# A change to a kernel

A Trainium2 kernel in raw Bass. Each change is traced through the code before it is run; then its result is given, and at the end why.

## The kernel

This version passes the check below. Parts that the changes do not touch are left out, as marked.

~~~python
from contextlib import ExitStack
import concourse.bass as bass
from concourse import mybir
F32 = mybir.dt.float32
F32R = mybir.dt.float32r
BF16 = mybir.dt.bfloat16
I32 = mybir.dt.int32
ALU = mybir.AluOpType
ACT = mybir.ActivationFunctionType
AX = mybir.AxisListType.X
P = 128
NEG = -1.0e30
def decoder_layer(nc, x, ctx_in, Wr, br, Wk, bk, Wv, bv, Wg, bg, Wo, bo, ln_g, ln_b,
                  maa_k, maa_v, maa_r, maa_g, time_decay, time_faaaa, Wq, Wkv, Wout,
                  router_w, w_gate, w_up, w_down, sw_gate, sw_up, sw_down, shared_gate_w, out):
    B, T, C = x.shape
    H = time_decay.shape[0]
    N = C // H
    L = ctx_in.shape[2]
    XH = 16
    XD = C // XH
    E, _, I = w_gate.shape
    SI = sw_gate.shape[1]
    KC = C // P
    GB = 4
    NG = B // GB
    GT = GB * T
    HT = GT // 2
    NR = E * I
    NF = NR + SI
    FB = -(-NF // P)
    FP = FB * P
    FN = 2 * FB
    TICKS = FN + 4
    LN_EPS = 1e-5
    GN_EPS = 1e-5 * 64
    assert T == P and KC == 2 and GT == 512 and N == 8 and XD == 16 and NF - (FB - 1) * P == 64
    es = ExitStack()
    with es:
        def sb(name, shape, dt):
            return es.enter_context(nc.sbuf_tensor(name, shape, dt))
        def sb_with_view(name, view, shape):
            at = -(-nc.sbuf_base // 32) * 32
            t = sb(name, shape, F32R)
            return t, nc.alloc_sbuf_tensor_at(view, shape, F32, offset=at)
        def sem(name):
            return es.enter_context(nc.semaphore(name))
        ident = sb("ident", [P, P], F32)
# ... lines 49 to 68 left out
        BR, BK, BG, LNG, LNB, MR, MK, MV, MG = range(9)
# ... lines 70 to 79 left out
        CWS = 3
# ... lines 81 to 89 left out
        A = sb("A", [P, 10240], F32)
# ... lines 91 to 93 left out
        XX = A[:, 2048:3072].rearrange("p (k b t) -> p k b t", k=KC, b=GB)
        vt = tokx
        gact = A[:, 3072:4096].rearrange("p (k n) -> p k n", k=KC)
        VW = 4 * N
# ... lines 98 to 102 left out
        cwT = A[0:E + 1, R2 + 3080:R2 + 3080 + GT]
# ... lines 104 to 106 left out
        QT = GT // 2
        ysb = rT
        def y_part_of(e):
            return A[:, e * QT:(e + 1) * QT]
# ... lines 111 to 120 left out
        S = sb("S", [P, 400], F32)
        taken = [0]
        def small(n, w):
            taken[0] += n * w
            return S[:, taken[0] - n * w:taken[0]].rearrange("p (n w) -> p n w", n=n)
# ... lines 126 to 129 left out
        cw = small(GB, E + 1)
# ... lines 131 to 139 left out
        cwD = nc.dram_tensor("cw_rows", (NG, E + 1, GT), F32, kind="Internal").ap()
        PSB = es.enter_context(nc.psum_tensor("bank", [P, 8, 512], F32))
        PS = [PSB[:, i, :] for i in range(8)]
# ... lines 143 to 180 left out
        xm_ready = sem("xm_ready")
# ... lines 182 to 232 left out
        cw_turned = sem("cw_turned")
        cwT_ready = sem("cwT_ready")
        cw_out = sem("cw_out")
        cwb_in = [sem(f"cwb_in{s}") for s in range(CWS)]
# ... lines 237 to 245 left out
        R_EXP = 14
        R_STEPS = 20
        GN_STEPS = 12
        CONSTS = 2 + 1 + 3 + 1 + 3 * GB + 2 + 2 + E + 1 + 3 + 3
        block = es.enter_context(nc.Block())
        sq = [Wr, Wk, Wv, Wg, None, Wo, Wq, Wout, None]
        W_V, W_KV, W_RT = 2, 4, 8
# ... lines 253 to 257 left out
        W_BANK = [0, 1, 5, 6, 7, 0, 1, 5, 6]
        W_EARLY = 4
        def taken_by_act(n):
            return n + 1 if n < W_V else n
        wd = w_down.rearrange("e i h -> (e i) h")
        RB = NR // P
        SB = SI // P
        FW = [(wGh, wGl, rawG, 0), (wGh, wGl, rawG, 1), (wUh, wUl, rawU, 0), (wUh, wUl, rawU, 1)]
        FD = [(0, 6), (6, RB), (RB, RB + SB)]
        NFW = len(FW) + len(FD) + 1
        def split_part(n, pool_side):
            if n < 4:
                hi, lo, raw, k = FW[n]
                w = slice(FCUT, NF) if pool_side else slice(0, FCUT)
                return hi[:, k, w], lo[:, k, w], raw[:, k, w]
            if n < 7:
                j0, j1 = FD[n - 4]
                cut = j0 + 2 * (j1 - j0) // 3
                w = slice(cut, j1) if pool_side else slice(j0, cut)
                return wDh[:, w, :], wDl[:, w, :], rawD[:, w, :]
            return wDh[0:64, FB - 1, :], wDl[0:64, FB - 1, :], rawD[0:64, FB - 1, :]
        FCUT = 2 * NF // 3
        def split_hi(n):
            if n < 4:
                hi, lo, raw, k = FW[n]
                return hi[:, k, 0:NF], raw[:, k, 0:NF]
            if n < 7:
                j0, j1 = FD[n - 4]
                return wDh[:, j0:j1, :], rawD[:, j0:j1, :]
            return wDh[0:64, FB - 1, :], rawD[0:64, FB - 1, :]
        F_LANDED = [32, 64, 96, 128, 144, 160, 176, 192]
        def expert_rows(j):
            cuts = sorted({j * P, min((j + 1) * P, NF)} | {n * I for n in range(1, E + 1) if j * P < n * I < (j + 1) * P})
            return [(a - j * P, b - j * P, min(a // I, E)) for a, b in zip(cuts, cuts[1:])]
        CW_DMAS = [len(expert_rows(n % FB)) for n in range(FN)]
        def cwb_landed(g, n):
            c = g * FN + n
            return 16 * sum(CW_DMAS[m % FN] for m in range(c % CWS, c + 1, CWS))
        POINTS = ["n0", "n1", "n2", "n3", "n4"] + [f"x{b}{p}" for b in range(GB) for p in "abc"] + ["r0"]
        COUNT = dict(n0=1, n1=2, n2=3, n3=4, n4=1, r0=3)
        for b in range(GB):
            for p in "abc":
                COUNT[f"x{b}{p}"] = 2
        LAST = dict(COUNT, x0a=1, x1a=1, x2a=1, r0=6)
        assert sum(COUNT.values()) == sum(LAST.values()) == TICKS
        def ticks_at(g, point):
            count = LAST if g == NG - 1 else COUNT
            first = sum(count[p] for p in POINTS[:POINTS.index(point)])
            return range(first, first + count[point])
        FIRST_PIECE = POINTS.index("x0a")
        def piece_at(point):
            n = POINTS.index(point) - FIRST_PIECE
            return n if 0 <= n < NFW else None
        @block.sync
        def _(sp):
# ... lines 313 to 334 left out
            for (j0, j1), src in zip(FD, (wd, wd, sw_down)):
                s0 = (j0 - (RB if j0 >= RB else 0)) * P
                sp.dma_start(rawD[:, j0:j1, :], src[s0:s0 + (j1 - j0) * P, :].rearrange("(j p) c -> p j c", p=P)).then_inc(f_in, 16)
            sp.dma_start(rawD[0:64, FB - 1, :], sw_down[SB * P:SI, :]).then_inc(f_in, 16)
            def ffn_tick(f, n):
                c = f * FN + n
                if n < FN:
                    if c >= CWS:
                        sp.wait_ge(h_scaled, c - CWS + 1)
                    for a, b, e in expert_rows(n % FB):
                        hs = slice((n // FB) * HT, (n // FB + 1) * HT)
                        sp.dma_start(cwb[a:b, c % CWS, :], cwD[f, e, hs].partition_broadcast(b - a)).then_inc(cwb_in[c % CWS], 16)
                for half, when in ((0, FB + 5), (1, TICKS - 1)):
                    if n == when:
                        sp.wait_ge(x3_ready, f * 2 + half + 1)
                        bs = slice(f * GB + 2 * half, f * GB + 2 * half + 2)
                        sp.dma_start(out[bs].rearrange("b t c -> t b c"), res[:, f % 2, 2 * half:2 * half + 2, :]).then_inc(out_done, 16)
            def point(g, name):
                if g:
                    for n in ticks_at(g, name):
                        ffn_tick(g - 1, n)
            for g in range(NG):
                sp.wait_ge(ctx_turned, g)
                sp.dma_start(cx[:], ctx_in[g * GB:(g + 1) * GB].rearrange("b t c -> t b c")).then_inc(ctx_arrived, 16)
                if g >= 2:
                    sp.wait_ge(out_done, 32 * (g - 1))
                sp.dma_start(res[:, g % 2], x[g * GB:(g + 1) * GB].rearrange("b t c -> t b c")).then_inc(xres_in, 16)
                for name in ("n0", "n1", "n2", "n3", "n4"):
                    point(g, name)
                if g + 1 < NG:
                    sp.wait_ge(vpad_ready, g * 8 + 8)
                    sp.wait_ge(y_part, g * 8 + 8)
                    sp.dma_start(tokx, x[(g + 1) * GB:(g + 2) * GB].rearrange("b t c -> t b c")).then_inc(x_in, 16)
                for b in range(GB):
                    for p in "abc":
                        point(g, f"x{b}{p}")
                point(g, "r0")
                sp.wait_ge(cwT_ready, g + 1)
                sp.dma_start(cwD[g], cwT).then_inc(cw_out, 16)
                sp.wait_ge(cw_out, 16 * (g + 1))
            for n in range(TICKS):
                ffn_tick(NG - 1, n)
            sp.wait_ge(out_done, 32 * NG)
        @block.gpsimd
        def _(pool):
            done = [0]
            def made(ins):
                done[0] += 1
                ins.then_inc(consts, 1)
                pool.wait_ge(consts, done[0])
# ... lines 385 to 397 left out
            headvar_made = done[0]
            def layer_rstd(s, g):
                i = 0 if s == 0 else 1
                pool.wait_ge(ln_mean[s], g * 4 + 4)
                pool.tensor_scalar(ve[:, i, :], mv[:, i, :, 1], LN_EPS, None, ALU.add).then_inc(ln_var[s], 1)
                pool.wait_ge(ln_var[s], g + 1)
                pool.tensor_tensor(rstd[:, i, :], ve[:, i, :], mhalf[:], ALU.pow).then_inc(ln_rstd[s], 1)
            layer_rstd(0, 0)
            def zero_edge(g):
                if g:
                    pool.wait_ge(o_part, g * 4)
                pool.memset(xnT[:, :, :, 0:1], 0.0).then_inc(edge_zero, 1)
# ... lines 410 to 415 left out
            def receptance(g, u):
                m, b = u // 4, u % 4
                if b == 0:
                    pool.wait_ge(r_ready, g * 2 + m + 1)
                if u == 0:
                    pool.wait_ge(mask_cols, 1)
                    if g:
                        pool.wait_ge(xn_turned[2], g * 4)
                if u >= 2:
                    pool.wait_ge(s_ready, g * 32 + 4 * (u - 1))
                pool.tensor_tensor(rbd[:, u % 2, :, :], rT[:, m, b * T:(b + 1) * T].unsqueeze(1).to_broadcast([P, 4, T]),
                                   mcol[:].unsqueeze(2).to_broadcast([P, 4, T]), ALU.mult).then_inc(rbd_ready, 1)
# ... lines 428 to 456 left out
            for t in (wDh, wDl):
                pool.memset(t[64:P, FB - 1, :].bitcast(F32), 0.0).then_inc(pads, 1)
            pool.wait_ge(pads, 6)
            def ffn_tick(f, n):
                if 2 <= n <= FN + 1:
                    c = f * FN + n - 2
                    pool.wait_ge(h_hi, c + 1)
                    pool.tensor_tensor(hT[:, c % 2, 1, :], hb[:, c % 2, :], hT[:, c % 2, 0, :].bitcast(F32),
                                       ALU.subtract).then_inc(h_lo, 1)
                if 1 <= n <= FN:
                    c = f * FN + n - 1
                    pool.wait_ge(gu_used, c + 1)
                    pool.wait_ge(cwb_in[c % CWS], cwb_landed(f, n - 1))
                    pool.tensor_tensor(hb[:, c % 2, :], hb[:, c % 2, :], cwb[:, c % CWS, :], ALU.mult).then_inc(h_scaled, 1)
            def point(g, name):
                if g:
                    for n in ticks_at(g, name):
                        ffn_tick(g - 1, n)
                elif piece_at(name) is not None and piece_at(name) < NFW - 1:
                    n = piece_at(name)
                    pool.wait_ge(f_hi, n + 1)
                    hi, lo, raw = split_part(n, True)
                    pool.tensor_tensor(lo, raw, hi.bitcast(F32), ALU.subtract).then_inc(f_lo[1], 1)
            for g in range(NG):
# ... lines 481 to 488 left out
                pool.tensor_tensor(res[:, g % 2], res[:, g % 2], boB[:].unsqueeze(1).to_broadcast([P, GB, C]), ALU.add).then_inc(xbo_ready, 1)
                point(g, "n1")
                point(g, "n2")
                layer_rstd(1, g)
                point(g, "n3")
                point(g, "n4")
                for b in range(GB):
                    point(g, f"x{b}a")
                    point(g, f"x{b}b")
                    if b == 1 and g + 1 < NG:
                        layer_rstd(0, g + 1)
                    for i in range(4):
                        pool.wait_ge(p_exp, g * 16 + 4 * b + i + 1)
                        e3 = pex[:, i, :].rearrange("p (h t) -> p h t", h=4)
                        pool.affine_select(out=e3, in_=e3, compare_op=ALU.is_ge, fill=0.0, base=0,
                                           pattern=[[0, 4], [1, T]], channel_multiplier=-1).then_inc(p_ready, 1)
                    point(g, f"x{b}c")
                point(g, "r0")
                layer_rstd(2, g)
                if g + 1 < NG:
                    zero_edge(g + 1)
                    receptance(g + 1, 0)
                    receptance(g + 1, 1)
            for n in range(TICKS):
                ffn_tick(NG - 1, n)
        @block.scalar
        def _(act):
# ... lines 516 to 520 left out
            def take_weight(n, dst):
                act.wait_ge(w_tp, n + 1)
                act.activation(dst, PS[W_BANK[n]][:, :].rearrange("p (i o) -> p i o", i=KC), ACT.Copy).then_inc(w_taken, 1)
            take_weight(0, wA[:, 0])
            take_weight(1, wA[:, 1])
            take_weight(3, wA[:, 3])
            def mixed_input(g):
                act.wait_ge(xn_turned[0], g * 4 + 4)
                act.wait_ge(edge_zero, g + 1)
                act.activation(xnT[:, 0, :, 1:T + 1], PS[2][:, :].rearrange("p (b t) -> p b t", b=GB), ACT.Copy).then_inc(xnT_act, 1)
            def take_rk(g):
                if g == 0:
                    act.wait_ge(row_in, 16 * 8)
                for m in range(2):
                    act.wait_ge(proj_done, g * 8 + m + 1)
                    act.activation(rT[:, m, :], PS[4 if m == 0 else 2][:, :], ACT.Identity, bias=cols[:, BR, m:m + 1]).then_inc(r_ready, 1)
                for m in range(2):
                    act.wait_ge(proj_done, g * 8 + 2 + m + 1)
                    act.activation(kT[:, m, :], PS[3 + m][:, :], ACT.Identity, bias=cols[:, BK, m:m + 1]).then_inc(k_ready, 1)
            def take_g(g):
                for m in range(2):
                    act.wait_ge(proj_done, g * 8 + 6 + m + 1)
                    act.activation(gact[:, m, :], PS[4 if m == 0 else 2][:, :], ACT.Silu, bias=cols[:, BG, m:m + 1]).then_inc(g_ready, 1)
            def pad_v(g, u):
                half, b = u // 4, u % 4
                if u == 0:
                    act.wait_ge(v_ready, g * 2 + 2)
                    if g == 0:
                        act.wait_ge(consts, 2 + 4 + 1)
                if u >= 2:
                    act.wait_ge(y_part, g * 8 + u - 1)
                act.activation(vpad[:, u % 2, :].rearrange("p (h n) -> p h n", n=VW)[:, :, 0:N],
                               vt[:, b, half * P:(half + 1) * P].rearrange("p (h n) -> p h n", n=N), ACT.Copy).then_inc(vpad_ready, 1)
            def take_y(g, e):
                act.wait_ge(y_part, g * 8 + 2 * (e + 1))
                if e:
                    act.wait_ge(var_done, g * 4 + e)
                act.activation(y_part_of(e), PS[4 + e % 2][:, 0:QT], ACT.Copy).then_inc(y_copied, 1)
                act.activation(y_sq, PS[4 + e % 2][:, 0:QT], ACT.Square).then_inc(y_squared, 1)
            def ffn_tick(f, n):
                if 2 <= n <= FN + 1:
                    c = f * FN + n - 2
                    act.wait_ge(h_scaled, c + 1)
                    if c >= 2:
                        act.wait_ge(down_done, c - 1)
                    act.activation(hT[:, c % 2, 0, :], hb[:, c % 2, :], ACT.Copy).then_inc(h_hi, 1)
                if 1 <= n <= FN:
                    c = f * FN + n - 1
                    act.wait_ge(gu_ready, c + 1)
                    if c >= 2:
                        act.wait_ge(h_lo, c - 1)
                    act.activation(hb[:, c % 2, :], PS[5 + c % 2][:, 0:HT], ACT.Silu).then_inc(silu_done, 1)
            def point(g, name):
                if g:
                    for n in ticks_at(g, name):
                        ffn_tick(g - 1, n)
                elif piece_at(name) is not None:
                    n = piece_at(name)
                    act.wait_ge(f_in, F_LANDED[n])
                    if n == 4:
                        act.wait_ge(w_tp, 9)
                    hi, raw = split_hi(n)
                    act.activation(hi, raw, ACT.Copy).then_inc(f_hi, 1)
            mixed_input(0)
            for n in range(2):
# ... lines 586 to 590 left out
            act.wait_ge(w_tp, W_KV + 1)
            act.activation(wK[:], PS[W_BANK[W_KV]][0:L, :], ACT.Copy).then_inc(w_taken, 1)
            take_weight(5, wO[:])
            take_weight(6, wX[:, 0])
            take_weight(7, wX[:, 1])
            act.wait_ge(w_tp, W_RT + 1)
            act.activation(wRh[:], PS[W_BANK[W_RT]][:, 0:KC * (E + 2)].rearrange("p (k e) -> p k e", k=KC), ACT.Copy).then_inc(w_taken, 1)
            for g in range(NG):
                pad_v(g, 0)
# ... lines 600 to 605 left out
                act.wait_ge(ctx_turned, g + 1)
                act.activation(cT, PS[0][0:L, :], ACT.Copy).then_inc(cT_ready, 1)
                point(g, "n0")
                for m in range(2):
# ... lines 610 to 612 left out
                    for w in range(2):
                        act.activation(kbd[:, m, w, :], PS[1 + m][:, :], ACT.Copy, scale=xcol[:, w:w + 1]).then_inc(kbd_ready, 1)
                point(g, "n1")
                point(g, "n2")
                point(g, "n3")
                act.wait_ge(xn_turned[1], g * 4 + 4)
                act.activation(xT1[:, 0, :], PS[1][:, :], ACT.Copy).then_inc(xT1_act, 1)
                point(g, "n4")
                for m in range(2):
                    act.wait_ge(qp_ready, g * 2 + m + 1)
                    act.activation(qT[:, m, :], PS[3 + m][:, :], ACT.Copy, scale=float(XD) ** -0.5).then_inc(q_ready, 1)
                for b in range(GB):
                    point(g, f"x{b}a")
                    act.wait_ge(nm_turned, g * 4 + b + 1)
                    if g == 0 and b == 0:
                        act.wait_ge(consts, CONSTS)
                    act.activation(nmT[0:2 * XH, :], PS[0].bitcast(BF16)[0:2 * XH, 0:P], ACT.Copy).then_inc(nmT_ready, 1)
                    point(g, f"x{b}b")
                    for i in range(4):
                        act.wait_ge(t_ready, g * 16 + 4 * b + i + 1)
                        if i == 0 and b:
                            act.wait_ge(o_part, g * 4 + b)
                        act.activation(pex[:, i, :], PS[i][:, :], ACT.Exp).then_inc(p_exp, 1)
                    point(g, f"x{b}c")
                point(g, "r0")
                if g + 1 < NG:
                    mixed_input(g + 1)
                act.wait_ge(xn_turned[2], g * 4 + 4)
                for k in range(2):
                    act.activation(xTf[:, 0, k, :], PS[k][:, :], ACT.Copy).then_inc(xTf_hi, 1)
                if g + 1 < NG:
                    take_rk(g + 1)
                act.wait_ge(r_step, g * R_STEPS + R_EXP)
                act.activation(r_e[:], r_z[:], ACT.Exp).then_inc(r_exp, 1)
                act.wait_ge(cw_turned, g + 1)
                if g + 1 < NG:
                    act.wait_ge(xm_ready, g * 8 + 16)
                act.activation(cwT, PS[1][0:E + 1, :], ACT.Copy).then_inc(cwT_ready, 1)
                if g + 1 < NG:
                    take_g(g + 1)
            for n in range(TICKS):
                ffn_tick(NG - 1, n)
        @block.tensor
        def _(pe):
            mm = nc.tensor.matmul
            def turn_weight(n):
                pe.wait_ge(w_in[n], 32 if n == W_RT else 16)
                bank = PS[W_BANK[n]]
                if n == W_KV:
# ... lines 662 to 673 left out
            def turn_norm(s, g, src, bank):
                for b in range(GB):
                    pe.wait_ge(xn_ready[s], g * 4 + b + 1)
                    for k in range(KC):
                        last = nc.tensor.transpose(PS[bank + k][:, b * T:(b + 1) * T], src[:, b, k * P:(k + 1) * P], ident[:])
                    last.then_inc(xn_turned[s], 1)
            RING = [4, 2, 3]
            def project(g, i):
                for m in range(2):
                    n = 2 * i + m
                    bank = PS[RING[n % 3]]
                    if n == 0 and g:
                        pe.wait_ge(yT_ready, g * 4)
                    elif n == 3 or n == 4:
                        pe.wait_ge(r_ready, g * 2 + n - 2)
                    elif n == 5 or n == 6:
                        pe.wait_ge(k_ready, g * 2 + n - 4)
                    elif n == 7:
                        pe.wait_ge(v_ready, g * 2 + 1)
                    for k in range(KC):
                        c = 2 * i + k
                        pe.wait_ge(xm_ready, g * 8 + c + 1)
                        if i == 2:
                            for b in range(2):
                                t = slice((2 * m + b) * T, (2 * m + b + 1) * T)
                                last = mm(bank[:, b * C:(b + 1) * C], xm[:, c % 4, t], wA[:, i, k, :],
                                          start=k == 0 and b == 0, stop=k == 1, skip_group_check=True)
                        else:
                            last = mm(bank[:, :], wA[:, i, k, m * P:(m + 1) * P], xm[:, c % 4, :], start=k == 0, stop=k == 1)
                    last.then_inc(proj_done, 1)
            def three(out_ap, wh, wl, xh, xl, start, stop, skip=False):
                mm(out_ap, wh, xh, start=start, stop=False, skip_group_check=skip)
                mm(out_ap, wh, xl, start=False, stop=False, skip_group_check=skip)
                return mm(out_ap, wl, xh, start=False, stop=stop, skip_group_check=skip)
            def gate_up(f, n):
                c, hf, j = f * FN + n, n // FB, n % FB
                js, t = slice(j * P, (j + 1) * P), slice(hf * HT, (hf + 1) * HT)
                if n == 0:
                    pe.wait_ge(xTf_hi, f * 2 + 2)
                    pe.wait_ge(xTf_lo, f * 2 + 2)
                if c >= 2:
                    pe.wait_ge(gu_used, c - 1)
                for a, wh, wl in ((0, wGh, wGl), (HT, wUh, wUl)):
                    for k in range(KC):
                        last = three(PS[5 + c % 2][:, a:a + HT], wh[:, k, js], wl[:, k, js], xTf[:, 0, k, t], xTf[:, 1, k, t],
                                     k == 0, k == 1, True)
                last.then_inc(gu_ready, 1)
            def down(f, n):
                c, hf, j = f * FN + n, n // FB, n % FB
                if j == 0 and c:
                    pe.wait_ge(x3_ready, f * 2 + hf)
                pe.wait_ge(h_lo, c + 1)
                hi, lo = hT[:, c % 2, 0, :], hT[:, c % 2, 1, :]
                for b in range(2):
                    t = slice(b * T, (b + 1) * T)
                    o = PS[7][:, b * C:(b + 1) * C]
                    mm(o, hi[:, t], wDh[:, j, :], start=(j == 0 and b == 0), stop=False, skip_group_check=True)
                    mm(o, hi[:, t], wDl[:, j, :], start=False, stop=False, skip_group_check=True)
                    last = mm(o, lo[:, t], wDh[:, j, :], start=False, stop=j == FB - 1, skip_group_check=True)
                last.then_inc(down_done, 1)
            def ffn_tick(f, n):
                if n < FN:
                    gate_up(f, n)
                if 3 <= n < FN + 3:
                    down(f, n - 3)
            def point(g, name):
                if g:
                    for n in ticks_at(g, name):
                        ffn_tick(g - 1, n)
# ... lines 743 to 756 left out
            for g in range(NG):
                def scores(u):
                    m, t = u // 4, slice((u % 4) * T, (u % 4 + 1) * T)
                    if u == 0:
                        if g == 0:
                            pe.wait_ge(w_taken, taken_by_act(8))
                            pe.wait_ge(router_lo, 1)
                        else:
                            pe.wait_ge(cwT_ready, g)
                        pe.wait_ge(g_ready, g * 2 + 2)
                        pe.wait_ge(v_ready, g * 2 + 2)
                    if u == 0 or u == 4:
# ... lines 769 to 775 left out
                def mixed(u):
                    b, e = u % 4, u // 2
                    if u % 2 == 0:
                        if e >= 2:
                            pe.wait_ge(y_squared, g * 4 + e - 1)
                        elif e == 1 and g >= 2:
                            pe.wait_ge(gu_used, (g - 1) * FN)
                    pe.wait_ge(vpad_ready, g * 8 + u + 1)
                    pe.wait_ge(pt_ready, g * 32 + 4 * u + 4)
# ... lines 785 to 790 left out
                def variance(e):
                    m, pair = e // 2, e % 2
                    if e == 0 and g >= 2:
                        pe.wait_ge(gu_used, (g - 1) * FN)
                    pe.wait_ge(y_squared, g * 4 + e + 1)
                    for q in range(2):
                        b = 2 * pair + q
                        last = mm(PS[6][32 * b:32 * b + 32, 0:P], headvar[:, m, :], y_sq[:, q * T:(q + 1) * T],
                                  start=m == 0, stop=m == 1, skip_group_check=True)
                    last.then_inc(var_done, 1)
# ... lines 801 to 834 left out
                def out_projection(src, ready, w, banks, done):
                    for q in range(2):
                        for k in range(KC):
                            if q == 0:
                                pe.wait_ge(*ready[k])
                            for b in range(2):
                                t = slice((2 * q + b) * T, (2 * q + b + 1) * T)
                                last = mm(PS[banks[q]][:, b * C:(b + 1) * C], src[:, k, t], w[:, k, :], start=k == 0 and b == 0,
                                          stop=k == 1, skip_group_check=True)
                        last.then_inc(done, 1)
                out_projection(gact, [(y_gated, g * 2 + 1), (y_gated, g * 2 + 2)], wO, (4, 0), wo_ready)
                point(g, "n3")
                turn_norm(1, g, tok1, 1)
                point(g, "n4")
                pe.wait_ge(xT1_act, g + 1)
                pe.wait_ge(xT1_dve, g + 1)
                for m in range(2):
# ... lines 852 to 870 left out
                def turn_maxima(b):
                    pe.wait_ge(nm_ready, g * 4 + b + 1)
                    nc.tensor.transpose(PS[0].bitcast(BF16)[0:2 * XH, 0:P], nm2[:].rearrange("p z h -> p (z h)"),
                                        identb[:]).then_inc(nm_turned, 1)
                def key_scores(b):
                    t = slice(b * T, (b + 1) * T)
                    pe.wait_ge(nmT_ready, g * 4 + b + 1)
                    for i in range(4):
                        for h in range(4):
                            mm(PS[i][:, h * T:(h + 1) * T], selc[:, 4 * i + h:4 * i + h + 1].to_broadcast([P, P]), nmT[:],
                               start=h == 0, stop=False, skip_group_check=True)
                    for h in range(4):
                        for i in range(4):
                            rows = slice(32 * i, 32 * i + 32)
                            last = mm(PS[i][:, h * T:(h + 1) * T], kbd[rows, h // 2, h % 2, t], qT[rows, h // 2, t], start=False, stop=True,
                                      skip_group_check=True)
                            if h == 3:
                                last.then_inc(t_ready, 1)
                def attend(b):
                    pe.wait_ge(p_ready, g * 16 + 4 * b + 4)
                    if b:
                        pe.wait_ge(yT_ready, g * 4 + b)
                    for m in range(2):
                        for s in range(2):
                            for w in range(2):
                                for i in range(4):
                                    v = xvp[:, b, 8 * m + 2 * i + w, :] if s == 0 else onesp[:, w, :]
                                    a = (2 * s + m) * T
                                    last = mm(PS[4][32 * i:32 * i + 32, a:a + T], v, pex[:, i, (2 * m + w) * T:(2 * m + w + 1) * T],
                                              start=w == 0, stop=w == 1, skip_group_check=True)
                    last.then_inc(o_part, 1)
# ... lines 902 to 906 left out
                    key_scores(b)
                    point(g, f"x{b}c")
                    attend(b)
                pe.wait_ge(yT_ready, g * 4 + 4)
                out_projection(yT, [(yT_ready, g * 4 + 4), (yT_ready, g * 4 + 4)], wX[:, 1], (0, 1), wout_ready)
                if g + 1 < NG:
                    turn_norm(0, g + 1, tokx, 2)
                point(g, "r0")
                turn_norm(2, g, tok2, 0)
                if g + 1 < NG:
                    project(g + 1, 0)
                    project(g + 1, 1)
                for b in range(GB):
                    t = slice(b * T, (b + 1) * T)
# ... lines 921 to 928 left out
                last.then_inc(route_ready, 1)
                if g + 1 < NG:
                    project(g + 1, 2)
                pe.wait_ge(cw_ready, g + 1)
                for b in range(GB):
                    last = nc.tensor.transpose(PS[1][0:E + 1, b * T:(b + 1) * T], cw[:, b, :], ident[:])
                last.then_inc(cw_turned, 1)
                if g + 1 < NG:
                    project(g + 1, 3)
                if g == 0:
                    pe.wait_ge(pads, 6)
                    pe.wait_ge(f_lo[0], NFW)
# ... lines 941 to 944 left out
        def _(dve):
            tt, ts, stt = nc.vector.tensor_tensor, nc.vector.tensor_scalar, nc.vector.scalar_tensor_tensor
            def pair(bank):
                return bank[:, :].rearrange("p (b c) -> p b c", b=2)
            def layer_stats(s, g, src):
                i = 0 if s == 0 else 1
                for b in range(GB):
                    nc.vector.bn_stats(st[:, i, b, :], src[:, b, :]).then_inc(ln_stats[s], 1)
                dve.wait_ge(ln_stats[s], g * 4 + GB)
                for b in range(GB):
                    nc.vector.bn_aggr(mv[:, i, b, :], st[:, i, b, :]).then_inc(ln_mean[s], 1)
            def layer_apply(s, g, src, dst):
                i = 0 if s == 0 else 1
                dve.wait_ge(ln_rstd[s], g + 1)
                for b in range(GB):
                    ts(dst[:, b, :], src[:, b, :], mv[:, i, b, 0:1], rstd[:, i, b:b + 1], ALU.subtract, ALU.mult).then_inc(xn_ready[s], 1)
# ... lines 961 to 965 left out
            def decay_args(n):
                hs = slice(n * H // 2, (n + 1) * H // 2)
                tt(decay[:, hs, :], dist.unsqueeze(1).to_broadcast([P, H // 2, P]), td[:, hs].unsqueeze(2).to_broadcast([P, H // 2, P]),
                   ALU.mult).then_inc(decay_arg, 1)
            layer_apply(0, 0, tokx, tokx)
            def input_differences(g):
                dve.wait_ge(xn_turned[0], g * 4 + 4)
                dve.wait_ge(edge_zero, g + 1)
                nc.vector.tensor_copy(xnT[:, 1, :, 1:T + 1], PS[3][:, :].rearrange("p (b t) -> p b t", b=GB)).then_inc(xnT_dve, 1)
                dve.wait_ge(xnT_act, g + 1)
                tt(XX[:, 0], xnT[:, 0, :, 0:T], xnT[:, 0, :, 1:T + 1], ALU.subtract).then_inc(xx_ready, 1)
                dve.wait_ge(xnT_dve, g + 1)
                tt(XX[:, 1], xnT[:, 1, :, 0:T], xnT[:, 1, :, 1:T + 1], ALU.subtract).then_inc(xx_ready, 1)
            def mixed_input(g, c):
                i, k = c // 2, c % 2
                if c < 2:
                    dve.wait_ge(xx_ready, g * 2 + c + 1)
                if c >= 4:
                    dve.wait_ge(proj_done, g * 8 + 2 * (i - 2) + 2)
                stt(xm[:, c % 4, :].rearrange("p (b t) -> p b t", b=GB), XX[:, k], cols[:, MR + i, k:k + 1],
                    xnT[:, k, :, 1:T + 1], ALU.mult, ALU.add).then_inc(xm_ready, 1)
            def take_v(g):
                for q in range(2):
                    dve.wait_ge(proj_done, g * 8 + 4 + q + 1)
                    if q == 0:
                        dve.wait_ge(xm_ready, g * 8 + 8)
                        if g == 0:
                            dve.wait_ge(head_step, 5)
                    tt(vt[:, 2 * q:2 * q + 2, :], pair(PS[2 if q == 0 else 3]), bvB[:].unsqueeze(1).to_broadcast([P, 2, C]),
                       ALU.add).then_inc(v_ready, 1)
            def decay_diagonal(n):
                dve.wait_ge(decay_cut, n + 1)
                for h in range(n * H // 2, (n + 1) * H // 2):
                    stt(decay[:, h, :], ident[:], tf[:, h:h + 1], decay[:, h, :], ALU.mult, ALU.add).then_inc(decay_ready, 1)
            input_differences(0)
            dve.wait_ge(row_in, 16 * 8)
# ... lines 1002 to 1037 left out
            tt(wRl[:], PS[W_BANK[W_RT]][:, 0:KC * (E + 2)].rearrange("p (k e) -> p k e", k=KC), wRh[:].bitcast(F32),
               ALU.subtract).then_inc(router_lo, 1)
            def ffn_tick(f, n):
                if n - 4 in (FB - 1, FN - 1):
                    half = (n - 4) // FB
                    dve.wait_ge(down_done, f * FN + (half + 1) * FB)
                    r = res[:, f % 2, 2 * half:2 * half + 2, :]
                    tt(r, pair(PS[7]), r, ALU.add).then_inc(x3_ready, 1)
                if 1 <= n <= FN:
                    c = f * FN + n - 1
                    dve.wait_ge(silu_done, c + 1)
                    tt(hb[:, c % 2, :], hb[:, c % 2, :], PS[5 + c % 2][:, HT:GT], ALU.mult).then_inc(gu_used, 1)
            def point(g, name):
                if g:
                    for n in ticks_at(g, name):
                        ffn_tick(g - 1, n)
                elif piece_at(name) is not None:
                    n = piece_at(name)
                    dve.wait_ge(f_hi, n + 1)
                    hi, lo, raw = split_part(n, False)
                    tt(lo, raw, hi.bitcast(F32), ALU.subtract).then_inc(f_lo[0], 1)
            for g in range(NG):
                X = res[:, g % 2]
                def weigh(u, i):
                    first = 16 * (u // 4) + 4 * i
                    if g == 0 and i == 0 and u % 4 == 0:
                        dve.wait_ge(decay_ready, (u // 4 + 1) * H // 2)
                    if u == 1 and i == 2 and g:
                        dve.wait_ge(cw_out, 16 * g)
                    dve.wait_ge(s_ready, g * 32 + 4 * u + i + 1)
                    if u >= 2 and i == 0:
                        dve.wait_ge(y_part, g * 8 + u - 1)
                    tt(att[:, (u % 2) * 4 + i, :].rearrange("p (j t) -> p j t", j=4), PS[i][:, :].rearrange("p (j t) -> p j t", j=4),
                       decay[:, first:first + 4, :], ALU.mult).then_inc(pt_ready, 1)
# ... lines 1072 to 1117 left out
                for q in range(2):
                    dve.wait_ge(wo_ready, g * 2 + q + 1)
                    tt(X[:, 2 * q:2 * q + 2, :], pair(PS[4 if q == 0 else 0]), X[:, 2 * q:2 * q + 2, :], ALU.add).then_inc(x1_ready, 1)
                dve.wait_ge(x1_ready, g * 2 + 2)
                layer_stats(1, g, X)
                layer_apply(1, g, X, tok1)
                point(g, "n3")
                dve.wait_ge(xn_turned[1], g * 4 + 4)
                nc.vector.tensor_copy(xT1[:, 1, :], PS[2][:, :]).then_inc(xT1_dve, 1)
                point(g, "n4")
                def maxima(b):
                    dve.wait_ge(x_scored, g * 32 + 8 * b + 8)
                    nc.vector.tensor_reduce(nm[:].rearrange("p (i h) -> p i h", i=4), PSB[:, 0:4, :].rearrange("p i (h t) -> p i h t", h=4),
                                            AX, ALU.max, negate=True).then_inc(max_ready, 1)
                    dve.wait_ge(max_ready, g * 4 + b + 1)
                    if g or b:
                        dve.wait_ge(nm_turned, g * 4 + b)
                    nc.vector.tensor_copy(nm2[:, 0, :], nm[:]).then_inc(nm_hi, 1)
                    dve.wait_ge(nm_hi, g * 4 + b + 1)
                    tt(nm2[:, 1, :], nm[:], nm2[:, 0, :], ALU.subtract).then_inc(nm_ready, 1)
                def attended(b):
                    dve.wait_ge(o_part, g * 4 + b + 1)
                    nc.vector.reciprocal(rec, PS[4][:, 2 * P:4 * P]).then_inc(rec_ready, 1)
                    dve.wait_ge(rec_ready, g * 4 + b + 1)
                    tt(yT[:, :, b * T:(b + 1) * T], PS[4][:, 0:2 * P].rearrange("p (m t) -> p m t", m=KC),
                       rec.rearrange("p (m t) -> p m t", m=KC), ALU.mult).then_inc(yT_ready, 1)
                for b in range(GB):
# ... lines 1145 to 1149 left out
                    point(g, f"x{b}b")
                    if b == 2 and g + 1 < NG:
                        layer_apply(0, g + 1, tokx, tokx)
                    point(g, f"x{b}c")
                    attended(b)
                for q in range(2):
                    dve.wait_ge(wout_ready, g * 2 + q + 1)
                    tt(X[:, 2 * q:2 * q + 2, :], pair(PS[q]), X[:, 2 * q:2 * q + 2, :], ALU.add).then_inc(x2_ready, 1)
                dve.wait_ge(x2_ready, g * 2 + 2)
                layer_stats(2, g, X)
                point(g, "r0")
                if g + 1 < NG:
                    input_differences(g + 1)
                layer_apply(2, g, X, tok2)
                if g + 1 < NG:
                    for c in range(4):
                        mixed_input(g + 1, c)
                for k in range(2):
# ... lines 1168 to 1173 left out
                def step(ins):
                    steps[0] += 1
                    ins.then_inc(r_step, 1)
                    dve.wait_ge(r_step, g * R_STEPS + steps[0])
                def over(a, n):
                    return a.unsqueeze(2).to_broadcast([P, GB, n])
# ... lines 1180 to 1201 left out
                assert steps[0] == R_STEPS, steps[0]
                nc.vector.tensor_copy(cw[:, :, E:E + 1], r_w[:, :, 1:2]).then_inc(cw_ready, 1)
                if g + 1 < NG:
                    take_v(g + 1)
# ... lines 1206 to 1208 left out
INPUTS = ['x', 'ctx_512', 'L0_attn_Wr', 'L0_attn_br', 'L0_attn_Wk', 'L0_attn_bk', 'L0_attn_Wv', 'L0_attn_bv', 'L0_attn_Wg',
# ... lines 1210 to 1213 left out
def kernel(**inputs):
# ... lines 1215 to 1219 left out
    for name in INPUTS:
        a = np.ascontiguousarray(inputs[name])
        arrays[f"in_{name}"] = a
        args.append(nc.dram_tensor(f"in_{name}", a.shape, mybir.dt.from_np(a.dtype), kind="ExternalInput").ap())
    shape = inputs['x'].shape
    args.append(nc.dram_tensor("out_x", shape, F32, kind="ExternalOutput").ap())
# ... lines 1226 to 1229 left out
~~~

## The check

Each version is built for the chip and then run in the instruction-level simulator with its race detector on. The run must end, and the outputs must be finite and agree with the reference within bounds. A version can fail by a data race, a semaphore race, a deadlock, NaN or inf, wrong values, a read of memory that it has not written, or a refusal by the build. The simulator fills memory that was never written with NaN and refuses most reads of bytes that still belong to an earlier tile.

## Change 1, to the kernel above

~~~diff
--- before.py
+++ after.py
@@ -31,7 +31,7 @@
     FB = -(-NF // P)
     FP = FB * P
     FN = 2 * FB
-    TICKS = FN + 4
+    TICKS = FN + 3
     LN_EPS = 1e-5
     GN_EPS = 1e-5 * 64
     assert T == P and KC == 2 and GT == 512 and N == 8 and XD == 16 and NF - (FB - 1) * P == 64
@@ -293,12 +293,12 @@
         def cwb_landed(g, n):
             c = g * FN + n
             return 16 * sum(CW_DMAS[m % FN] for m in range(c % CWS, c + 1, CWS))
-        POINTS = ["n0", "n1", "n2", "n3", "n4"] + [f"x{b}{p}" for b in range(GB) for p in "abc"] + ["r0"]
-        COUNT = dict(n0=1, n1=2, n2=3, n3=4, n4=1, r0=3)
+        POINTS = ["n0", "n1", "n2", "n3", "n4", "n5"] + [f"x{b}{p}" for b in range(GB) for p in "abc"] + ["y0", "r0", "r1"]
+        COUNT = dict(n0=1, n1=2, n2=3, n3=2, n4=2, n5=2, y0=1, r0=3, r1=1)
         for b in range(GB):
-            for p in "abc":
-                COUNT[f"x{b}{p}"] = 2
-        LAST = dict(COUNT, x0a=1, x1a=1, x2a=1, r0=6)
+            for p, k in (("a", 2), ("b", 1), ("c", 2)):
+                COUNT[f"x{b}{p}"] = k
+        LAST = dict(COUNT, n2=2, n5=1, r0=5)
         assert sum(COUNT.values()) == sum(LAST.values()) == TICKS
         def ticks_at(g, point):
             count = LAST if g == NG - 1 else COUNT
@@ -344,7 +344,7 @@
                     for a, b, e in expert_rows(n % FB):
                         hs = slice((n // FB) * HT, (n // FB + 1) * HT)
                         sp.dma_start(cwb[a:b, c % CWS, :], cwD[f, e, hs].partition_broadcast(b - a)).then_inc(cwb_in[c % CWS], 16)
-                for half, when in ((0, FB + 5), (1, TICKS - 1)):
+                for half, when in ((0, FB + 8), (1, TICKS - 1)):
                     if n == when:
                         sp.wait_ge(x3_ready, f * 2 + half + 1)
                         bs = slice(f * GB + 2 * half, f * GB + 2 * half + 2)
@@ -359,7 +359,7 @@
                 if g >= 2:
                     sp.wait_ge(out_done, 32 * (g - 1))
                 sp.dma_start(res[:, g % 2], x[g * GB:(g + 1) * GB].rearrange("b t c -> t b c")).then_inc(xres_in, 16)
-                for name in ("n0", "n1", "n2", "n3", "n4"):
+                for name in ("n0", "n1", "n2", "n3", "n4", "n5"):
                     point(g, name)
                 if g + 1 < NG:
                     sp.wait_ge(vpad_ready, g * 8 + 8)
@@ -368,7 +368,9 @@
                 for b in range(GB):
                     for p in "abc":
                         point(g, f"x{b}{p}")
+                point(g, "y0")
                 point(g, "r0")
+                point(g, "r1")
                 sp.wait_ge(cwT_ready, g + 1)
                 sp.dma_start(cwD[g], cwT).then_inc(cw_out, 16)
                 sp.wait_ge(cw_out, 16 * (g + 1))
@@ -458,15 +460,15 @@
                 pool.memset(t[64:P, FB - 1, :].bitcast(F32), 0.0).then_inc(pads, 1)
             pool.wait_ge(pads, 6)
             def ffn_tick(f, n):
-                if 2 <= n <= FN + 1:
-                    c = f * FN + n - 2
+                if 1 <= n <= FN:
+                    c = f * FN + n - 1
                     pool.wait_ge(h_hi, c + 1)
                     pool.tensor_tensor(hT[:, c % 2, 1, :], hb[:, c % 2, :], hT[:, c % 2, 0, :].bitcast(F32),
                                        ALU.subtract).then_inc(h_lo, 1)
-                if 1 <= n <= FN:
-                    c = f * FN + n - 1
+                if n < FN:
+                    c = f * FN + n
                     pool.wait_ge(gu_used, c + 1)
-                    pool.wait_ge(cwb_in[c % CWS], cwb_landed(f, n - 1))
+                    pool.wait_ge(cwb_in[c % CWS], cwb_landed(f, n))
                     pool.tensor_tensor(hb[:, c % 2, :], hb[:, c % 2, :], cwb[:, c % CWS, :], ALU.mult).then_inc(h_scaled, 1)
             def point(g, name):
                 if g:
@@ -492,6 +494,7 @@
                 layer_rstd(1, g)
                 point(g, "n3")
                 point(g, "n4")
+                point(g, "n5")
                 for b in range(GB):
                     point(g, f"x{b}a")
                     point(g, f"x{b}b")
@@ -503,8 +506,10 @@
                         pool.affine_select(out=e3, in_=e3, compare_op=ALU.is_ge, fill=0.0, base=0,
                                            pattern=[[0, 4], [1, T]], channel_multiplier=-1).then_inc(p_ready, 1)
                     point(g, f"x{b}c")
+                point(g, "y0")
+                layer_rstd(2, g)
                 point(g, "r0")
-                layer_rstd(2, g)
+                point(g, "r1")
                 if g + 1 < NG:
                     zero_edge(g + 1)
                     receptance(g + 1, 0)
@@ -558,14 +563,14 @@
                 act.activation(y_part_of(e), PS[4 + e % 2][:, 0:QT], ACT.Copy).then_inc(y_copied, 1)
                 act.activation(y_sq, PS[4 + e % 2][:, 0:QT], ACT.Square).then_inc(y_squared, 1)
             def ffn_tick(f, n):
-                if 2 <= n <= FN + 1:
-                    c = f * FN + n - 2
+                if 1 <= n <= FN:
+                    c = f * FN + n - 1
                     act.wait_ge(h_scaled, c + 1)
                     if c >= 2:
                         act.wait_ge(down_done, c - 1)
                     act.activation(hT[:, c % 2, 0, :], hb[:, c % 2, :], ACT.Copy).then_inc(h_hi, 1)
-                if 1 <= n <= FN:
-                    c = f * FN + n - 1
+                if n < FN:
+                    c = f * FN + n
                     act.wait_ge(gu_ready, c + 1)
                     if c >= 2:
                         act.wait_ge(h_lo, c - 1)
@@ -615,9 +620,10 @@
                 point(g, "n1")
                 point(g, "n2")
                 point(g, "n3")
+                point(g, "n4")
                 act.wait_ge(xn_turned[1], g * 4 + 4)
                 act.activation(xT1[:, 0, :], PS[1][:, :], ACT.Copy).then_inc(xT1_act, 1)
-                point(g, "n4")
+                point(g, "n5")
                 for m in range(2):
                     act.wait_ge(qp_ready, g * 2 + m + 1)
                     act.activation(qT[:, m, :], PS[3 + m][:, :], ACT.Copy, scale=float(XD) ** -0.5).then_inc(q_ready, 1)
@@ -634,9 +640,11 @@
                             act.wait_ge(o_part, g * 4 + b)
                         act.activation(pex[:, i, :], PS[i][:, :], ACT.Exp).then_inc(p_exp, 1)
                     point(g, f"x{b}c")
-                point(g, "r0")
+                point(g, "y0")
                 if g + 1 < NG:
                     mixed_input(g + 1)
+                point(g, "r0")
+                point(g, "r1")
                 act.wait_ge(xn_turned[2], g * 4 + 4)
                 for k in range(2):
                     act.activation(xTf[:, 0, k, :], PS[k][:, :], ACT.Copy).then_inc(xTf_hi, 1)
@@ -644,12 +652,10 @@
                     take_rk(g + 1)
                 act.wait_ge(r_step, g * R_STEPS + R_EXP)
                 act.activation(r_e[:], r_z[:], ACT.Exp).then_inc(r_exp, 1)
-                act.wait_ge(cw_turned, g + 1)
-                if g + 1 < NG:
-                    act.wait_ge(xm_ready, g * 8 + 16)
-                act.activation(cwT, PS[1][0:E + 1, :], ACT.Copy).then_inc(cwT_ready, 1)
                 if g + 1 < NG:
                     take_g(g + 1)
+                act.wait_ge(cw_turned, g + 1)
+                act.activation(cwT, PS[6][0:E + 1, :], ACT.Copy).then_inc(cwT_ready, 1)
             for n in range(TICKS):
                 ffn_tick(NG - 1, n)
         @block.tensor
@@ -734,8 +740,8 @@
             def ffn_tick(f, n):
                 if n < FN:
                     gate_up(f, n)
-                if 3 <= n < FN + 3:
-                    down(f, n - 3)
+                if 2 <= n < FN + 2:
+                    down(f, n - 2)
             def point(g, name):
                 if g:
                     for n in ticks_at(g, name):
@@ -761,8 +767,6 @@
                         if g == 0:
                             pe.wait_ge(w_taken, taken_by_act(8))
                             pe.wait_ge(router_lo, 1)
-                        else:
-                            pe.wait_ge(cwT_ready, g)
                         pe.wait_ge(g_ready, g * 2 + 2)
                         pe.wait_ge(v_ready, g * 2 + 2)
                     if u == 0 or u == 4:
@@ -792,6 +796,8 @@
                     m, pair = e // 2, e % 2
                     if e == 0 and g >= 2:
                         pe.wait_ge(gu_used, (g - 1) * FN)
+                    if e == 0 and g:
+                        pe.wait_ge(cwT_ready, g)
                     pe.wait_ge(y_squared, g * 4 + e + 1)
                     for q in range(2):
                         b = 2 * pair + q
@@ -844,8 +850,9 @@
                         last.then_inc(done, 1)
                 out_projection(gact, [(y_gated, g * 2 + 1), (y_gated, g * 2 + 2)], wO, (4, 0), wo_ready)
                 point(g, "n3")
+                point(g, "n4")
                 turn_norm(1, g, tok1, 1)
-                point(g, "n4")
+                point(g, "n5")
                 pe.wait_ge(xT1_act, g + 1)
                 pe.wait_ge(xT1_dve, g + 1)
                 for m in range(2):
@@ -907,12 +914,14 @@
                     key_scores(b)
                     point(g, f"x{b}c")
                     attend(b)
+                point(g, "y0")
                 pe.wait_ge(yT_ready, g * 4 + 4)
                 out_projection(yT, [(yT_ready, g * 4 + 4), (yT_ready, g * 4 + 4)], wX[:, 1], (0, 1), wout_ready)
                 if g + 1 < NG:
                     turn_norm(0, g + 1, tokx, 2)
                 point(g, "r0")
                 turn_norm(2, g, tok2, 0)
+                point(g, "r1")
                 if g + 1 < NG:
                     project(g + 1, 0)
                     project(g + 1, 1)
@@ -929,12 +938,11 @@
                 last.then_inc(route_ready, 1)
                 if g + 1 < NG:
                     project(g + 1, 2)
+                    project(g + 1, 3)
                 pe.wait_ge(cw_ready, g + 1)
                 for b in range(GB):
-                    last = nc.tensor.transpose(PS[1][0:E + 1, b * T:(b + 1) * T], cw[:, b, :], ident[:])
+                    last = nc.tensor.transpose(PS[6][0:E + 1, b * T:(b + 1) * T], cw[:, b, :], ident[:])
                 last.then_inc(cw_turned, 1)
-                if g + 1 < NG:
-                    project(g + 1, 3)
                 if g == 0:
                     pe.wait_ge(pads, 6)
                     pe.wait_ge(f_lo[0], NFW)
@@ -1038,13 +1046,13 @@
             tt(wRl[:], PS[W_BANK[W_RT]][:, 0:KC * (E + 2)].rearrange("p (k e) -> p k e", k=KC), wRh[:].bitcast(F32),
                ALU.subtract).then_inc(router_lo, 1)
             def ffn_tick(f, n):
-                if n - 4 in (FB - 1, FN - 1):
-                    half = (n - 4) // FB
+                if n - 3 in (FB - 1, FN - 1):
+                    half = (n - 3) // FB
                     dve.wait_ge(down_done, f * FN + (half + 1) * FB)
                     r = res[:, f % 2, 2 * half:2 * half + 2, :]
                     tt(r, pair(PS[7]), r, ALU.add).then_inc(x3_ready, 1)
-                if 1 <= n <= FN:
-                    c = f * FN + n - 1
+                if n < FN:
+                    c = f * FN + n
                     dve.wait_ge(silu_done, c + 1)
                     tt(hb[:, c % 2, :], hb[:, c % 2, :], PS[5 + c % 2][:, HT:GT], ALU.mult).then_inc(gu_used, 1)
             def point(g, name):
@@ -1120,11 +1128,12 @@
                     tt(X[:, 2 * q:2 * q + 2, :], pair(PS[4 if q == 0 else 0]), X[:, 2 * q:2 * q + 2, :], ALU.add).then_inc(x1_ready, 1)
                 dve.wait_ge(x1_ready, g * 2 + 2)
                 layer_stats(1, g, X)
+                point(g, "n3")
                 layer_apply(1, g, X, tok1)
-                point(g, "n3")
+                point(g, "n4")
                 dve.wait_ge(xn_turned[1], g * 4 + 4)
                 nc.vector.tensor_copy(xT1[:, 1, :], PS[2][:, :]).then_inc(xT1_dve, 1)
-                point(g, "n4")
+                point(g, "n5")
                 def maxima(b):
                     dve.wait_ge(x_scored, g * 32 + 8 * b + 8)
                     nc.vector.tensor_reduce(nm[:].rearrange("p (i h) -> p i h", i=4), PSB[:, 0:4, :].rearrange("p i (h t) -> p i h t", h=4),
@@ -1152,15 +1161,17 @@
                         layer_apply(0, g + 1, tokx, tokx)
                     point(g, f"x{b}c")
                     attended(b)
+                point(g, "y0")
                 for q in range(2):
                     dve.wait_ge(wout_ready, g * 2 + q + 1)
                     tt(X[:, 2 * q:2 * q + 2, :], pair(PS[q]), X[:, 2 * q:2 * q + 2, :], ALU.add).then_inc(x2_ready, 1)
                 dve.wait_ge(x2_ready, g * 2 + 2)
                 layer_stats(2, g, X)
-                point(g, "r0")
                 if g + 1 < NG:
                     input_differences(g + 1)
+                point(g, "r0")
                 layer_apply(2, g, X, tok2)
+                point(g, "r1")
                 if g + 1 < NG:
                     for c in range(4):
                         mixed_input(g + 1, c)
~~~

### Trace

1. The diff in order.
 - `TICKS` goes from `FN + 4` to `FN + 3`. New points `n5`, `y0`, `r1` appear, with new `COUNT` and `LAST`.
 - SP: the half-0 output moves to tick `FB + 8`; SP calls `n5`, `y0`, `r1`.
 - Pool: h_lo and h_scaled each run one tick earlier. `layer_rstd(2, g)` moves between `y0` and `r0`; `zero_edge(g + 1)` now follows `r0` and `r1`.
 - ACT: h_hi and silu one tick earlier. `mixed_input(g + 1)` sits before `r0`. cwT is read from `PS[6]` after `take_g`, without the `xm_ready` wait.
 - PE: down at `n - 2`. The `cwT_ready` wait moves from `scores` to `variance(0)`. Points are reordered, `project(g + 1, 3)` precedes the cw transposes, and these go to `PS[6]`.
 - DVE: gu_used and x3 one tick earlier. `n3` comes before `layer_apply(1)`, and `input_differences(g + 1)` before `r0`.

2. The counts. The old sum is 1+2+3+4+1 + 24 + 3 = 38 = `FN + 4`, so FN = 34 and FB = 17. The new sum is 12 for n0..n5, 4*(2+1+2) = 20 for the x points, and 1+3+1 for y0, r0, r1: 37 = `FN + 3`. `LAST` takes one from n2 and one from n5 and adds two to r0: 37 again. The assert holds. `FIRST_PIECE` becomes 6 and the eight pieces still run x0a..x2b; `n5` gives -1, hence None.

3. Does the one-tick shift form a cycle inside the FFN? At tick n PE issues gate_up(n), which needs gu_used of chunk n-2 (DVE tick n-2). ACT makes h_hi(n-1), needing h_scaled(n-1) from Pool tick n-1 and the down of chunk n-3 (PE tick n-1), then silu(n) from the same tick's gate_up. DVE multiplies chunk n, then Pool makes h_lo(n-1) and h_scaled(n). PE's down(n-2) needs h_lo(n-2) from Pool tick n-1. First trip n=0: gate_up, silu, gu_used, h_scaled. Middle n=19: DVE's x3 half 0 needs down_done of 17 chunks, the last issued at PE tick 18, and PE's down(17) at tick 19 waits for it. Last n=36: x3 half 1 needs down(33), issued at tick 35. The chain is acyclic when taken alone.

4. The points near n3 to n5. Pool's `layer_rstd(1, g)` precedes its `n3` and needs `ln_mean` from DVE before its own `n3`. DVE's `layer_apply(1)` then needs `ln_rstd`, already made. PE runs `n4` and then `turn_norm(1)`, fed by `layer_apply`, which DVE issues before `n4`. ACT runs `n4` and then waits on `xn_turned[1]`. No engine waits here on work that another has placed after the same point.

5. The points y0, r0, r1. `layer_rstd(2, g)` on Pool waits `ln_mean[2]`, issued by DVE before `r0`: fine. PE's `turn_norm(0, g + 1, tokx, 2)` stands before `r0`, so `xn_turned[0]` for ACT and DVE is made early enough.

6. Does `edge_zero` also arrive early enough? ACT's `mixed_input(g + 1)`, now after `y0` and before `r0`, holds `act.wait_ge(edge_zero, g + 1)` with the argument g+1, so it needs g+2. DVE's `input_differences(g + 1)`, also before its `r0`, waits for the same value. The printed incrementer is `pool.memset(xnT[:, :, :, 0:1], 0.0).then_inc(edge_zero, 1)` in `zero_edge`, one per call. The first group's call gives 1 (its line is left out, but group 0 needs it), and `zero_edge(g + 1)` gives g+2. On Pool that call follows `point(g, "r0")` and `point(g, "r1")`.

7. Trip g=0. `point` does no ticks, and `piece_at("r0")` is 13, hence None. Pool passes straight to `zero_edge(1)`, whose `o_part` wait for 4 is met by attend. ACT and DVE get edge_zero = 2. No trouble.

8. Trip g=1, taking `g + 1 < NG`. The points before r0 hold 12 + 20 + 1 = 33 ticks, so `ticks_at(1, "r0")` is 33, 34, 35 with f=0. Before r0 ACT has done tick 32: h_hi for chunk 31, count 32. It then calls `mixed_input(2)` and waits for edge_zero ≥ 3, while the count is 2. DVE stops at the same value. Pool finishes y0 and enters r0 at tick 33: `pool.wait_ge(h_hi, 33)`. The 33rd h_hi is ACT's tick 33, behind its blocked `mixed_input(2)`. Pool never reaches `zero_edge(2)`. ACT waits for Pool and Pool for ACT.

9. Could another order free it? Waits on a queue hold what follows them, and each of the two increments stands behind the other's wait. No timing matters. In the earlier code ACT and DVE ran `r0` before their `edge_zero` waits, so Pool could get through its ticks.

10. Is there a middle group with ticks? NG is not printed. With NG = 2 only g=1 would have ticks, it would always use `LAST`, and `COUNT` would serve nothing beyond its sum. The `g >= 2` waits in SP, `mixed` and `variance` would be dead too. The separate distribution points to NG ≥ 3, so g=1 does call `mixed_input(2)`.

11. The move of cwT to bank 6. In a middle group, gate_up's last chunk c = f*34+33 is odd and uses `PS[6]`. DVE's read of it precedes `cw_ready`, so the transposes are safe, and `variance(0)` waits `cwT_ready`. After the last group PE's tick 1 writes `PS[6]` with only a long-met gu_used wait printed, while ACT may still be copying cwT. Lines 941 to 944 are left out. This is a possible PSUM conflict, but it lies after g=NG-1.

12. xTf is rewritten by ACT after `r1`. Silu of chunk 33 at tick 33 has waited for gu_ready, so the previous group's reads are over.

13. Ranking: the cycle over `edge_zero` and `h_hi` in group 1 holds on every schedule and comes well before the bank 6 question of the last group. The forecast is a hang.

Verdict before the run: it deadlocks (chance of passing: 3 in 100).

### Result

The version deadlocked.

~~~text
DeadlockException: Deadlock detected!
simulate(): machine quiescent with 54 timeline(s) still parked — deadlock:
  core 0 I-187: parked on SemWait { wait: SyncWait { sync_type: semaphore, id: 224, ant_name: Some("x3_ready"), wait_mode: sem_ge_imm, wait_value: Some(2), wait_reg: None }, receive_overhead_ns: 0 }
  core 0 I-1993: parked on SemWait { wait: SyncWait { sync_type: semaphore, id: 155, ant_name: Some("edge_zero"), wait_mode: sem_ge_imm, wait_value: Some(3), wait_reg: None }, receive_overhead_ns: 8 }
  core 0 I-4984: parked on SemWait { wait: SyncWait { sync_type: semaphore, id: 222, ant_name: Some("h_lo"), wait_mode: sem_ge_imm, wait_value: Some(33), wait_reg: None }, receive_overhead_ns: 29 }
~~~

## Trying a fix

Step 8 found this: I-1993 is parked on `edge_zero` for 3 and I-4984 on `h_lo` for 33, behind Pool's first tick of `r0`. The repair must zero the edge before Pool's `r0`, after `layer_rstd(2, g)`. Step 11's unordered reuse of `PS[6]` needs a `cwT_ready` wait too.

~~~diff
--- before.py
+++ after.py
@@ -509,8 +509,9 @@
                 point(g, "y0")
                 layer_rstd(2, g)
+                if g + 1 < NG:
+                    zero_edge(g + 1)
                 point(g, "r0")
                 point(g, "r1")
                 if g + 1 < NG:
-                    zero_edge(g + 1)
                     receptance(g + 1, 0)
                     receptance(g + 1, 1)
@@ -718,4 +719,5 @@
                     pe.wait_ge(xTf_hi, f * 2 + 2)
                     pe.wait_ge(xTf_lo, f * 2 + 2)
+                    pe.wait_ge(cwT_ready, f + 1)
                 if c >= 2:
                     pe.wait_ge(gu_used, c - 1)
~~~

`zero_edge(g + 1)` now needs only `o_part` and the `ln_mean[2]` wait before it, both made ahead of `input_differences(g + 1)`, so the cycle is gone. The `cwT_ready` wait orders ACT's copy before the final `gate_up` writes `PS[6]`; ACT makes that copy before its own last ticks, so no new cycle arises. The remaining risk is a memory overlap or a point order in left-out lines, which the deadlock hid. Chance of passing: 82 in 100.

The patched version passed the check.

The run confirms that the deadlock is cured, without a chip run. "must" is too strong for the place after `layer_rstd(2, g)`: the printed lines ask only for a place behind Pool's last `x` point and ahead of `r0`, on either side of `y0` and of `layer_rstd(2, g)`. Ahead of `x3c` the `o_part` wait would hang, since PE's `attend(3)` stands behind PE ticks that need Pool's. "needs only" omits `pool.wait_ge(ln_var[s], g + 1)`, met by Pool's own increment. "unordered reuse" guesses at lines 941 to 944; that hunk is unproven alone. It gives up overlap of the tail's tick 0 with the `cwT` copy; waiting at `n == 1` would keep it.

## Why change 1 failed

The deciding rule is that each queue holds what follows a wait. Before the change `r0` stood ahead of the `edge_zero` waits on ACT and DVE, as it stood ahead of `zero_edge(g + 1)` on Pool, so Pool could get through its ticks. A chip would hang too (not run there); the Trainium skill's page on debugging hangs lists unsatisfiable semaphore waits as a usual cause.

The trace in hindsight. The forecast was right, and by the true cause. Step 8 decided it, resting on the g+2 count of step 6 and the 33 ticks; steps 6 and 8 hold. One aside in step 10 is wrong: with NG = 2 `COUNT` would still serve beyond its sum, since `LAST` is built from it; the forecast does not rest on that. Step 6 took the first group's `zero_edge` call from left-out lines, and step 10 inferred NG ≥ 3; the wait value 3 on `edge_zero` bears out both. Step 11's doubt, PE's tick 1 of the tail writing `PS[6]` while ACT copies cwT, was never reached by the failing run. The printed lines order nothing there, and lines left out near it keep it likely only. The patched version orders the two with its `cwT_ready` wait, so its pass does not settle whether the doubt was real.

To carry over. When a change moves a consumer's wait ahead of a block of pipelined ticks, and the ticks of the engine that makes the increment wait on the consumer's ticks in that block, check that this engine issues the increment ahead of those ticks of its own, and try the first group in which those ticks are not empty.
